# A change to a kernel

A Trainium2 kernel in Tile for eight cores. Each change is traced through the code before it is run; then its result is given, and at the end why.

## The inputs

From the reference program:

~~~python
kernel_name = 'mk_cond_seq_d2_seqx_r4_335717'
~~~

The reference program's inputs, by name, type and shape, before any split over the cores:

~~~text
x: bfloat16 [4, 512, 256]
cond_2048: bfloat16 [4, 512]
mask_BxSx1_fk1: bfloat16 [4, 512, 1]
mask_BxS_ff1: bfloat16 [4, 512]
L0_cond_ln_w: bfloat16 [256]
L0_cond_ln_b: bfloat16 [256]
L0_cond_Wq: bfloat16 [256, 256]
L0_cond_bq: bfloat16 [256]
L0_cond_Wk: bfloat16 [256, 256]
L0_cond_bk: bfloat16 [256]
L0_cond_Wv: bfloat16 [256, 256]
L0_cond_bv: bfloat16 [256]
L0_cond_W_emb: bfloat16 [512, 512]
L0_cond_b_emb: bfloat16 [512]
L0_cond_ln2_w: bfloat16 [256]
L0_cond_ln2_b: bfloat16 [256]
L0_cond_W_out: bfloat16 [256, 256]
L0_cond_b_out: bfloat16 [256]
L1_cond_norm_w: bfloat16 [256]
L1_cond_norm_b: bfloat16 [256]
L1_cond_q_w: bfloat16 [256, 256]
L1_cond_q_b: bfloat16 [256]
L1_cond_k_w: bfloat16 [256, 256]
L1_cond_k_b: bfloat16 [256]
L1_cond_v_w: bfloat16 [256, 256]
L1_cond_v_b: bfloat16 [256]
L1_cond_emb_w: bfloat16 [512, 512]
L1_cond_emb_b: bfloat16 [512]
L1_cond_sb_norm_w: bfloat16 [256]
L1_cond_sb_norm_b: bfloat16 [256]
L1_cond_out_w: bfloat16 [256, 256]
L1_cond_out_b: bfloat16 [256]
~~~

## The kernel

This version passes the check below. Lines that stand in the diff are not repeated here, as marked.

~~~python
import concourse.bass as bass
from concourse import mybir
from concourse.libnrt import CoreAddress, get_dma_mask_from_physical
from concourse.replica_groups import logical_to_physical_core_id
BF = mybir.dt.bfloat16
F32 = mybir.dt.float32
ACTF = mybir.ActivationFunctionType
# ... lines 8 to 20 stand in the diff
def _route(arm, rank):
    dst = _phys(arm, rank)
    a = CoreAddress.from_physical(dst)
    mask = get_dma_mask_from_physical(_phys(arm, arm.logical % 8), dst)
    return dict(pid=a.pnc, routing_id=a.rid, dma_engine_mask=mask)
def _to_rank0_total(arm):
    dst = _phys(arm, 0)
    return sum(bin(get_dma_mask_from_physical(_phys(arm, r), dst)).count("1") for r in range(8))
def kernel(tc, ins, outs):
    with tc.sbuf_pool(name="sb", bufs=1) as sb, tc.psum_pool(name="ps", bufs=1) as psp:
        _body(tc, ins, outs[0], sb, psp)
def _body(tc, ins, out, sb, psp):
    nc = tc.nc
    V, S, G, T = nc.vector, nc.scalar, nc.gpsimd, nc.tensor
# ... lines 35 to 425 stand in the diff
~~~

## The check

Each version is built for the chip and then run in the instruction-level simulator with its race detector on. The run must end, and the outputs must be finite and agree with the reference within bounds. A version can fail by a data race, a semaphore race, a deadlock, NaN or inf, wrong values, a read of memory that it has not written, or a refusal by the build. The simulator fills memory that was never written with NaN and refuses most reads of bytes that still belong to an earlier tile. Tile gives a tile its slot at its first write; tiles of one tag take their slots in the order in which the code first writes them, while other ready work may be reordered; a deadlock over slots is found when the kernel is built.

## Change 1, to the kernel above

~~~diff
--- before.py
+++ after.py
@@ -8,13 +8,13 @@
 ALU = mybir.AluOpType
 AX = mybir.AxisListType
 PAIR = ("core_a", "core_b")
-SHIFT = 64.0
+SHIFT = 40.0
 def input_shard_spec():
     return {
         "x": (PAIR, "hbm", None),
         "cond_2048": (PAIR, None),
-        "mask_BxSx1_fk1": (PAIR, None, None),
-        "mask_BxS_ff1": (PAIR, None),
+        "mask_BxSx1_fk1": (PAIR, "hbm", None),
+        "mask_BxS_ff1": (PAIR, "hbm"),
     }
 def _phys(arm, rank):
     return logical_to_physical_core_id(arm.logical - arm.logical % 8 + rank, arm.node_id_4)
@@ -35,391 +35,337 @@
     count = [0]
     def sbt(shape, dt, name):
         return sb.tile(shape, dt, name=name, tag=name)
-    def ps(bank, shape, dt=F32, banks=1):
+    def ps(bank, shape, dt=F32):
         count[0] += 1
         n = f"p{count[0]}"
         return psp.tile(shape, dt, name=n, tag=n, offset=bank * 2048)
-    xp0 = sbt([128, 2, 256], BF, "xp0")
-    xp1 = sbt([128, 2, 256], BF, "xp1")
+    eb = sbt([128, 2, 4], F32, "eb")
+    ap_ = sbt([128, 2, 128], BF, "ap")
+    xo1 = sbt([128, 514], BF, "xo1")
+    xp1 = sbt([128, 514], BF, "xp1")
     all0 = sbt([128, 8, 256], BF, "all0")
     all1 = sbt([128, 8, 256], BF, "all1")
+    def col(name, n=2):
+        t = sbt([128, n], BF, "c_" + name)
+        nc.sync.dma_start(out=t[:], in_=ins[name].rearrange("(c p) -> p c", p=128))
+        return t
+    def row(name, n=256):
+        t = sbt([1, n], BF, "r_" + name)
+        nc.sync.dma_start(out=t[:], in_=ins[name].rearrange("(o n) -> o n", o=1))
+        return t
+    def wt(name, k=2, n=256):
+        t = sbt([128, k, n], BF, "w_" + name)
+        nc.sync.dma_start(out=t[:], in_=ins[name].rearrange("(c p) n -> p c n", p=128))
+        return t
     x = sbt([128, 2, 256], BF, "x")
     nc.sync.dma_start(out=x[:], in_=ins["x"][0].rearrange("(t p) d -> p t d", p=128))
-    def col(eng, name, n=2):
-        t = sbt([128, n], BF, "c_" + name)
-        eng.dma_start(out=t[:], in_=ins[name].rearrange("(c p) -> p c", p=128))
-        return t
-    def row(eng, name, n=256):
-        t = sbt([1, n], BF, "r_" + name)
-        eng.dma_start(out=t[:], in_=ins[name].rearrange("(o n) -> o n", o=1))
-        return t
-    def wt(eng, name, k=2, n=256):
-        t = sbt([128, k, n], BF, "w_" + name)
-        eng.dma_start(out=t[:], in_=ins[name].rearrange("(c p) n -> p c n", p=128))
-        return t
-    lnw0 = col(nc.sync, "L0_cond_ln_w")
-    lnb0 = col(nc.sync, "L0_cond_ln_b")
-    wk0 = wt(nc.scalar, "L0_cond_Wk")
-    wq0 = wt(nc.scalar, "L0_cond_Wq")
-    wv0 = wt(nc.sync, "L0_cond_Wv")
-    bq0 = row(nc.sync, "L0_cond_bq")
-    bv0 = row(nc.sync, "L0_cond_bv")
-    V.memset(xp0[:], 0.0)
-    V.memset(xp1[:], 0.0)
-    V.memset(all0[:], 0.0)
-    V.memset(all1[:], 0.0)
-    off = nc.sync.partition_id() % 2 * 256
-    offo = 256 - off
-    mkc = sbt([128, 2, 4], BF, "mkc")
-    mkb = sbt([128, 512], BF, "mkb")
+    lnw0 = col("L0_cond_ln_w")
+    lnb0 = col("L0_cond_ln_b")
+    wk0 = wt("L0_cond_Wk")
     m0 = ins["mask_BxSx1_fk1"][0].rearrange("t o -> (t o)")
-    m1 = ins["mask_BxS_ff1"][0]
-    for i, o in enumerate((off, offo)):
-        nc.sync.dma_start(out=mkb[:, i * 256:(i + 1) * 256],
-                          in_=m0[bass.ds(o, 256)].rearrange("(o n) -> o n", o=1).partition_broadcast(128)
-                          if False else m0[bass.ds(o, 256)].rearrange("(o n) -> o n", o=1).broadcast_to([128, 256]))
-        nc.sync.dma_start(out=mkc[:, 0, 2 * i:2 * i + 2], in_=m0[bass.ds(o, 256)].rearrange("(t p) -> p t", p=128))
-        nc.sync.dma_start(out=mkc[:, 1, 2 * i:2 * i + 2], in_=m1[bass.ds(o, 256)].rearrange("(t p) -> p t", p=128))
+    mkb = sbt([128, 256], BF, "mkb")
+    nc.sync.dma_start(out=mkb[:], in_=m0.rearrange("(o n) -> o n", o=1).broadcast_to([128, 256]))
+    wq0 = wt("L0_cond_Wq")
+    bq0 = row("L0_cond_bq")
+    wv0 = wt("L0_cond_Wv")
+    bv0 = row("L0_cond_bv")
+    mkc0 = sbt([128, 2], BF, "mkc0")
+    nc.sync.dma_start(out=mkc0[:], in_=m0.rearrange("(t p) -> p t", p=128))
     cnd = sbt([128, 4], BF, "cnd")
-    G.dma_start(out=cnd[:], in_=ins["cond_2048"][0].rearrange("(c p) -> p c", p=128))
-    wemb0 = wt(G, "L0_cond_W_emb", 4, 512)
-    bemb0 = col(nc.sync, "L0_cond_b_emb", 4)
-    ln2w0 = col(nc.sync, "L0_cond_ln2_w")
-    ln2b0 = col(nc.sync, "L0_cond_ln2_b")
-    wout0 = wt(nc.sync, "L0_cond_W_out")
-    bout0 = row(nc.sync, "L0_cond_b_out")
-    lnw1 = col(nc.sync, "L1_cond_norm_w")
-    lnb1 = col(nc.sync, "L1_cond_norm_b")
-    wq1 = wt(nc.sync, "L1_cond_q_w")
-    wk1 = wt(nc.sync, "L1_cond_k_w")
-    qb1 = row(nc.sync, "L1_cond_q_b")
-    wv1 = wt(nc.sync, "L1_cond_v_w")
-    bv1 = row(nc.sync, "L1_cond_v_b")
-    wemb1 = wt(nc.sync, "L1_cond_emb_w", 4, 512)
-    bemb1 = col(nc.sync, "L1_cond_emb_b", 4)
-    ln2w1 = col(nc.sync, "L1_cond_sb_norm_w")
-    ln2b1 = col(nc.sync, "L1_cond_sb_norm_b")
-    wout1 = wt(nc.sync, "L1_cond_out_w")
-    bout1 = row(nc.sync, "L1_cond_out_b")
+    nc.sync.dma_start(out=cnd[:], in_=ins["cond_2048"][0].rearrange("(c p) -> p c", p=128))
+    wemb0 = wt("L0_cond_W_emb", 4, 512)
+    bemb0 = col("L0_cond_b_emb", 4)
+    ln2w0 = col("L0_cond_ln2_w")
+    ln2b0 = col("L0_cond_ln2_b")
+    wout0 = wt("L0_cond_W_out")
+    bout0 = row("L0_cond_b_out")
+    lnw1 = col("L1_cond_norm_w")
+    lnb1 = col("L1_cond_norm_b")
+    nc.sync.dma_start(out=xo1[:, 512:514], in_=ins["mask_BxS_ff1"][0].rearrange("(t p) -> p t", p=128))
+    wk1 = wt("L1_cond_k_w")
+    wq1 = wt("L1_cond_q_w")
+    qb1 = col("L1_cond_q_b")
+    wv1 = wt("L1_cond_v_w")
+    bv1 = row("L1_cond_v_b")
+    wout1 = wt("L1_cond_out_w")
+    bout1 = row("L1_cond_out_b")
+    bemb1 = col("L1_cond_emb_b", 4)
+    ln2w1 = col("L1_cond_sb_norm_w")
+    ln2b1 = col("L1_cond_sb_norm_b")
+    wemb1 = wt("L1_cond_emb_w", 4, 512)
     identf = sbt([128, 128], F32, "identf")
     ident = sbt([128, 128], BF, "ident")
     G.memset(identf[:], 0.0)
     G.affine_select(out=identf[:], in_=identf[:], compare_op=ALU.not_equal, fill=1.0, base=0,
                     pattern=[[-1, 128]], channel_multiplier=1)
-    G.tensor_copy(ident[:], identf[:])
-    ones = sbt([128, 256], BF, "ones")
-    G.memset(ones[:], 1.0)
-    eps = sbt([128, 1], F32, "eps")
-    G.memset(eps[:], 1e-5)
+    V.tensor_copy(ident[:], identf[:])
     bdm = sbt([128, 128], F32, "bdm")
-    abd = sbt([128, 2, 132], BF, "abd")
-    G.memset(bdm[:], 0.0)
-    G.memset(abd[:], 0.0)
+    bdb = sbt([128, 128], BF, "bdb")
+    ones = sbt([1, 128], BF, "ones")
+    zrow = sbt([1, 400], BF, "zrow")
+    shf = sbt([128, 1], F32, "shf")
+    V.memset(bdm[:], 0.0)
     for j in range(4):
-        G.memset(bdm[32 * j:32 * j + 32, 32 * j:32 * j + 32], 1.0)
-        G.memset(abd[32 * j:32 * j + 32, :, 128 + j:129 + j], 1.0)
-    ve0 = sbt([128, 4, 2, 129], BF, "ve0")
-    G.memset(ve0[:, :, :, 128:129], 1.0)
-    ve1 = sbt([128, 4, 16, 17], BF, "ve1")
-    G.memset(ve1[:, :, :, 16:17], 1.0)
-    one0 = sbt([128, 4], F32, "one0")
-    G.memset(one0[:], 0.0)
-    zrow = sbt([1, 400], BF, "zrow")
-    G.memset(zrow[:], 0.0)
-    for j in range(4):
-        G.memset(one0[32 * j:32 * j + 1, :], 1.0)
-    qrow = sbt([1, 16, 32], BF, "qrow")
-    G.memset(qrow[:], 0.0)
-    G.memset(qrow[:, :, 0:1], -SHIFT)
-    G.memset(qrow[:, :, 1:3], 1.0)
-    wqp = sbt([128, 2, 16, 32], BF, "wqp")
-    wkp = sbt([128, 2, 16, 32], BF, "wkp")
-    G.memset(wqp[:], 0.0)
-    G.memset(wkp[:], 0.0)
+        V.memset(bdm[32 * j:32 * j + 32, 32 * j:32 * j + 32], 1.0)
+    V.tensor_copy(bdb[:], bdm[:])
+    V.memset(ones[:], 1.0)
+    V.memset(zrow[:], 0.0)
+    V.memset(shf[:], -SHIFT)
+    par = sbt([128, 2], F32, "par")
+    for i in range(2):
+        V.tensor_reduce(par[:, i:i + 1], identf[:].rearrange("p (a b c) -> p a b c", a=4, b=2)[:, :, i, :],
+                        AX.XY, ALU.add)
     cc_cm = tc.collective(replica_groups=[list(range(8))],
-                          shared_outs=[xp0[:], xp1[:], all0[:], all1[:]], sems=4)
+                          shared_outs=[eb[:, 1, :], ap_[:], xp1[:], all0[:], all1[:]], sems=5)
     cc = cc_cm.__enter__()
     def exchange(dst, src, sem):
         for arm in tc.SwitchCoreId([mybir.EngineType.Pool], n=128):
-            cc.remote_dma(dst[:], src[:], remote_sem=cc.sems[sem], **_route(arm, (arm.logical % 8) ^ 1))
-        cc.wait_inc(cc.sems[sem], 16, acquire=[dst[:]])
-    mbc = sbt([128, 4], F32, "mbc")
-    V.tensor_scalar(mbc[:], mkc[:, 0, :], 1.0, 1e6, ALU.subtract, ALU.mult)
-    mbb = sbt([128, 512], F32, "mbb")
+            cc.remote_dma(dst, src, remote_sem=cc.sems[sem], **_route(arm, (arm.logical % 8) ^ 1))
+        cc.wait_inc(cc.sems[sem], 16, acquire=[dst])
+    def tof(c, n, name):
+        t = sbt([128, n], F32, name)
+        G.tensor_copy(t[:], c)
+        return t
+    lw0 = tof(lnw0[:], 2, "lw0")
+    lb0 = tof(lnb0[:], 2, "lb0")
+    def ln(dst, src, name):
+        st = sbt([128, 6], F32, name + "st")
+        mv = sbt([128, 2], F32, name + "mv")
+        rs = sbt([128, 1], F32, name + "rs")
+        V.bn_stats(st[:], src)
+        V.bn_aggr(mv[:], st[:])
+        G.tensor_scalar(rs[:], mv[:, 1:2], 1e-5, -0.5, ALU.add, ALU.pow)
+        V.tensor_scalar(dst, src, mv[:, 0:1], rs[:], ALU.subtract, ALU.mult)
+    def ln_T(srcs, w, b, dst, bank, nm):
+        h = sbt([128, 2, 256], BF, nm + "h")
+        p = ps(bank, [128, 2, 2, 128], BF)
+        for t in range(2):
+            ln(h[:, t, :], srcs[t], f"{nm}{t}")
+        for t in range(2):
+            for d in range(2):
+                T.transpose(p[:, t, d, :], h[:, t, d * 128:(d + 1) * 128], ident[:])
+            o = dst.rearrange("p (d n) -> p d n", d=2)
+            V.tensor_scalar(o[:, 0, t * 128:(t + 1) * 128], p[:, t, 0, :], w[:, 0:1], b[:, 0:1], ALU.mult, ALU.add)
+            S.activation(o[:, 1, t * 128:(t + 1) * 128], p[:, t, 1, :], ACTF.Identity, bias=b[:, 1:2],
+                         scale=w[:, 1:2])
+    xo0 = sbt([128, 512], BF, "xo0")
+    ln_T([x[:, 0, :], x[:, 1, :]], lw0, lb0, xo0[:], 0, "l0")
+    x0 = xo0[:].rearrange("p (d n) -> p d n", d=2)
+    def proj_T(p, w, xs, n=1):
+        for c in range(2):
+            for h in range(n):
+                for d in range(2):
+                    T.matmul(p[:, c, h * (256 // n):(h + 1) * (256 // n)], w[:, d, c * 128:(c + 1) * 128],
+                             xs[:, d, h * (256 // n):(h + 1) * (256 // n)], start=d == 0, stop=d == 1)
+    def proj_N(p, w, xs, brow):
+        for t in range(2):
+            for d in range(2):
+                T.matmul(p[:, t, :], xs[:, d, t * 128:(t + 1) * 128], w[:, d, :], start=d == 0, stop=False)
+            T.matmul(p[:, t, :], ones[:], brow[:], start=False, stop=True)
+    mbb = sbt([128, 256], F32, "mbb")
     G.tensor_scalar(mbb[:], mkb[:], 1.0, 1e6, ALU.subtract, ALU.mult)
-    mkf = sbt([128, 2, 4], F32, "mkf")
-    G.tensor_copy(mkf[:], mkc[:])
-    def ln_stats(srcs, name):
-        n = len(srcs)
-        st = sbt([128, n, 6], F32, name + "st")
-        mv = sbt([128, n, 2], F32, name + "mv")
-        rs = sbt([128, n], F32, name + "rs")
-        for i, s_ in enumerate(srcs):
-            V.bn_stats(st[:, i, :], s_)
-            V.bn_aggr(mv[:, i, :], st[:, i, :])
-        S.activation(rs[:], mv[:, :, 1], ACTF.Ln, bias=eps[:], scale=1.0)
-        S.activation(rs[:], rs[:], ACTF.Exp, scale=-0.5)
-        return mv, rs
-    def ln_apply(dst, src, mv, rs, i):
-        V.tensor_scalar(dst, src, mv[:, i, 0:1], rs[:, i:i + 1], ALU.subtract, ALU.mult)
-    def tocols(c, n, name):
-        t = sbt([128, n], F32, name)
-        G.tensor_copy(t[:], c[:])
-        return t
-    lw0 = tocols(lnw0, 2, "lw0")
-    lb0 = tocols(lnb0, 2, "lb0")
-    mv, rs = ln_stats([x[:, 0, :], x[:, 1, :]], "l0")
-    xh = sbt([128, 2, 256], BF, "xh")
-    for t in range(2):
-        ln_apply(xh[:, t, :], x[:, t, :], mv, rs, t)
-    xo0 = sbt([128, 2, 256], BF, "xo0")
-    def transposes(src, bank, evac):
-        p = ps(bank, [128, 2, 256], BF)
-        for d in range(2):
-            for t in range(2):
-                T.transpose(p[:, d, t * 128:(t + 1) * 128], src[:, t, d * 128:(d + 1) * 128], ident[:])
-        evac(p)
-    def evac_ln(dst, w, b):
-        def f(p):
-            V.tensor_scalar(dst[:, 0, :], p[:, 0, :], w[:, 0:1], b[:, 0:1], ALU.mult, ALU.add)
-            S.activation(dst[:, 1, :], p[:, 1, :], ACTF.Identity, bias=b[:, 1:2], scale=w[:, 1:2])
-        return f
-    transposes(xh, 0, evac_ln(xo0, lw0, lb0))
-    exchange(xp0, xo0, 0)
-    pkT = [ps(1, [128, 2, 256]), ps(2, [128, 2, 256])]
-    pk = [ps(3, [128, 2, 256]), ps(4, [128, 2, 256])]
-    pv = [ps(5, [128, 2, 256]), ps(6, [128, 2, 256])]
-    pq = ps(7, [128, 2, 256])
-    def proj_T(p, w, xs):
+    mk0 = tof(mkc0[:], 2, "mk0")
+    pkT = ps(1, [128, 2, 256])
+    pq = ps(2, [128, 2, 256])
+    pv = ps(3, [128, 2, 256])
+    proj_T(pkT, wk0, x0)
+    proj_N(pq, wq0, x0, bq0)
+    proj_N(pv, wv0, x0, bv0)
+    kT = sbt([128, 2, 256], F32, "kT")
+    kmx = sbt([128, 2], F32, "kmx")
+    ekT = sbt([128, 2, 256], BF, "ekT")
+    for c in range(2):
+        V.tensor_tensor_reduce(kT[:, c, :], pkT[:, c, :], mbb[:], 1.0, -3e38, ALU.add, ALU.max, kmx[:, c:c + 1])
+        V.tensor_scalar(eb[:, 0, c:c + 1], kmx[:, c:c + 1], -1.0, None, ALU.mult)
+        S.activation(ekT[:, c, :], kT[:, c, :], ACTF.Exp, bias=eb[:, 0, c:c + 1], scale=1.0,
+                     accum_out=eb[:, 0, 2 + c:3 + c])
+    exchange(eb[:, 1, :], eb[:, 0, :], 0)
+    pke = ps(4, [128, 2, 256], BF)
+    ke = sbt([128, 2, 256], BF, "ke")
+    for t in range(2):
         for c in range(2):
-            for d in range(2):
-                T.matmul(p[:, c, :], w[:, d, c * 128:(c + 1) * 128], xs[:, d, :], start=d == 0, stop=d == 1)
-    def proj_N(p, w, xs, brow, close=True):
-        for t in range(2):
-            for d in range(2):
-                T.matmul(p[:, t, :], xs[:, d, t * 128:(t + 1) * 128], w[:, d, :],
-                         start=d == 0, stop=close and brow is None and d == 1)
-            if brow is not None:
-                T.matmul(p[:, t, :], ones[0:1, 0:128], brow[:], start=False, stop=True)
-    proj_T(pkT[0], wk0, xo0)
-    proj_N(pq, wq0, xo0, bq0)
-    proj_N(pv[0], wv0, xo0, bv0)
-    proj_T(pkT[1], wk0, xp0)
-    proj_N(pv[1], wv0, xp0, bv0)
-    kmx = sbt([128, 2, 2], F32, "kmx")
-    junk = sbt([128, 256], F32, "junk")
-    for h in range(2):
-        for c in range(2):
-            V.tensor_tensor_reduce(junk[:], pkT[h][:, c, :], mbb[:, h * 256:(h + 1) * 256], 1.0, -3e38,
-                                   ALU.add, ALU.max, kmx[:, c, h:h + 1])
-    nkm = sbt([128, 2], F32, "nkm")
-    V.tensor_tensor(nkm[:], kmx[:, :, 0], kmx[:, :, 1], ALU.max)
-    dg = sbt([128, 2, 128], BF, "dg")
-    for c in range(2):
-        V.tensor_scalar(dg[:, c, :], ident[:], nkm[:, c:c + 1], -1.0, ALU.mult, ALU.mult)
-    ke = sbt([128, 4, 256], BF, "ke")
-    for h, xs in ((0, xo0), (1, xp0)):
-        for t in range(2):
-            for d in range(2):
-                T.matmul(pk[h][:, t, :], xs[:, d, t * 128:(t + 1) * 128], wk0[:, d, :], start=d == 0, stop=False)
-            for c in range(2):
-                T.matmul(pk[h][:, t, c * 128:(c + 1) * 128], ones[:, 0:128], dg[:, c, :], start=False, stop=c == 1)
-    for h in range(2):
-        for t in range(2):
-            i = 2 * h + t
-            S.activation(ke[:, i, :], pk[h][:, t, :], ACTF.Exp, bias=mbc[:, i:i + 1], scale=1.0)
-            V.tensor_scalar(ve0[:, i, :, 0:128], pv[h][:, t, :].rearrange("p (g l) -> p g l", g=2),
-                            mkf[:, 0, i:i + 1], None, ALU.mult)
+            T.transpose(pke[:, t, c * 128:(c + 1) * 128], ekT[:, c, t * 128:(t + 1) * 128], ident[:])
+    vv = sbt([128, 2, 256], BF, "vv")
+    for t in range(2):
+        S.activation(vv[:, t, :], pv[:, t, :], ACTF.Copy, scale=mk0[:, t:t + 1])
+    V.tensor_copy(ke[:, 0, :], pke[:, 0, :])
+    S.copy(ke[:, 1, :], pke[:, 1, :])
+    pa = ps(5, [128, 2, 128])
+    for g in range(2):
+        for t in range(2):
+            T.matmul(pa[:, g, :], ke[:, t, g * 128:(g + 1) * 128], vv[:, t, g * 128:(g + 1) * 128],
+                     start=t == 0, stop=t == 1)
+    ao = sbt([128, 2, 128], BF, "ao")
+    V.tensor_tensor(ao[:], pa[:], bdm[:].unsqueeze(1).broadcast_to([128, 2, 128]), ALU.mult)
+    exchange(ap_[:], ao[:], 1)
     qmx = sbt([128, 2, 8], F32, "qmx")
+    qs = sbt([128, 2, 8, 32], F32, "qs")
+    qe = sbt([128, 2, 256], BF, "qe")
     V.tensor_reduce(qmx[:].rearrange("p t h -> p (t h)"),
                     pq[:].rearrange("p t (h d) -> p (t h) d", d=32), AX.X, ALU.max)
-    qs = sbt([128, 2, 8, 32], F32, "qs")
     V.tensor_tensor(qs[:].rearrange("p t h d -> p (t h) d"), pq[:].rearrange("p t (h d) -> p (t h) d", d=32),
                     qmx[:].rearrange("p t h -> p (t h)").unsqueeze(2).broadcast_to([128, 16, 32]), ALU.subtract)
-    qe = sbt([128, 2, 256], BF, "qe")
     S.activation(qe[:], qs[:].rearrange("p t h d -> p t (h d)"), ACTF.Exp)
-    qT = sbt([128, 2, 256], BF, "qT")
-    def evac_copy(dst):
-        def f(p):
-            V.tensor_copy(dst[:, 0, :], p[:, 0, :])
-            S.copy(dst[:, 1, :], p[:, 1, :])
-        return f
-    transposes(qe, 0, evac_copy(qT))
-    pa = ps(1, [128, 2, 256])
-    rS = sbt([128, 2], F32, "rS")
+    pqe = ps(6, [128, 2, 256], BF)
+    qeT = sbt([128, 2, 256], BF, "qeT")
     for g in range(2):
-        for i in range(4):
-            T.matmul(pa[:, g, 0:129], ke[:, i, g * 128:(g + 1) * 128], ve0[:, i, g, :], start=i == 0, stop=i == 3)
-    V.reciprocal(rS[:], pa[:, :, 128])
+        for t in range(2):
+            T.transpose(pqe[:, g, t * 128:(t + 1) * 128], qe[:, t, g * 128:(g + 1) * 128], ident[:])
+    V.tensor_copy(qeT[:, 0, :], pqe[:, 0, :])
+    S.copy(qeT[:, 1, :], pqe[:, 1, :])
+    pqs = ps(7, [128, 2, 256])
+    qn = sbt([128, 2, 256], F32, "qn")
     for g in range(2):
-        V.scalar_tensor_tensor(abd[:, g, 0:128], pa[:, g, 0:128], rS[:, g:g + 1], bdm[:], ALU.mult, ALU.mult)
-    py = [ps(2, [128, 2, 256]), ps(3, [128, 2, 256])]
-    yn = sbt([128, 2, 256], F32, "yn")
-    rq = sbt([128, 2, 2, 4], F32, "rq")
-    for t in range(2):
-        for g in range(2):
-            T.matmul(py[t][:, g, 0:132], qT[:, g, t * 128:(t + 1) * 128], abd[:, g, :], start=True, stop=True)
-        V.reciprocal(rq[:, t], py[t][:, :, 128:132])
-        V.tensor_tensor(yn[:, t, :].rearrange("p (g h l) -> p g h l", g=2, h=4),
-                        py[t][:, :, 0:128].rearrange("p g (h l) -> p g h l", h=4),
-                        rq[:, t].unsqueeze(3).broadcast_to([128, 2, 4, 32]), ALU.mult)
-    cex = sbt([128, 4], F32, "cex")
-    S.activation(cex[:], cnd[:], ACTF.Exp, scale=-1.0)
-    V.tensor_scalar(cex[:], cex[:], 1.0, None, ALU.add)
-    V.reciprocal(cex[:], cex[:])
+        T.matmul(pqs[:, g, :], bdb[:], qeT[:, g, :], start=True, stop=True)
+        V.tensor_tensor(qn[:, g, :], qeT[:, g, :], pqs[:, g, :], ALU.divide)
+    ff = sbt([128, 2, 2], F32, "ff")
+    tot = sbt([128, 2], F32, "tot")
+    fs = sbt([128, 2, 2], F32, "fs")
+    V.tensor_tensor(tot[:], eb[:, 0, 0:2], eb[:, 1, 0:2], ALU.min)
+    V.tensor_tensor(ff[:], tot[:].unsqueeze(1).broadcast_to([128, 2, 2]), eb[:, :, 0:2], ALU.subtract)
+    S.activation(ff[:], ff[:], ACTF.Exp)
+    V.tensor_tensor(fs[:], ff[:], eb[:, :, 2:4], ALU.mult)
+    V.tensor_tensor(tot[:], fs[:, 0, :], fs[:, 1, :], ALU.add)
+    V.reciprocal(tot[:], tot[:])
+    V.tensor_tensor(fs[:], ff[:], tot[:].unsqueeze(1).broadcast_to([128, 2, 2]), ALU.mult)
+    qT = sbt([128, 2, 2, 256], BF, "qT")
+    for g in range(2):
+        V.tensor_scalar(qT[:, 0, g, :], qn[:, g, :], fs[:, 0, g:g + 1], None, ALU.mult)
+        S.activation(qT[:, 1, g, :], qn[:, g, :], ACTF.Copy, scale=fs[:, 1, g:g + 1])
+    cth = sbt([128, 4], F32, "cth")
     sc = sbt([128, 4], BF, "sc")
-    V.tensor_tensor(sc[:], cnd[:], cex[:], ALU.mult)
+    S.activation(cth[:], cnd[:], ACTF.Tanh, scale=0.5)
+    V.scalar_tensor_tensor(sc[:], cth[:], 1.0, cnd[:], ALU.add, ALU.mult)
     def cond(wemb, bemb, w2, b2, bank, nm):
         p = ps(bank, [128, 4])
         for c in range(4):
             for k in range(4):
                 T.matmul(p[:, c:c + 1], wemb[:, k, c * 128:(c + 1) * 128], sc[:, k:k + 1], start=k == 0, stop=k == 3)
         e = sbt([128, 4], F32, nm + "e")
-        V.tensor_tensor(e[:], p[:], bemb[:], ALU.add)
-        V.tensor_scalar(e[:, 0:2], e[:, 0:2], 1.0, None, ALU.add)
+        e1 = sbt([128, 2], F32, nm + "e1")
         AB = sbt([128, 4], F32, nm + "AB")
-        nAB = sbt([128, 4], F32, nm + "nAB")
-        V.tensor_tensor(AB[:, 0:2], e[:, 0:2], w2[:], ALU.mult)
-        V.tensor_tensor(AB[:, 2:4], e[:, 0:2], b2[:], ALU.mult)
-        V.tensor_tensor(AB[:, 2:4], AB[:, 2:4], e[:, 2:4], ALU.add)
-        V.tensor_scalar(nAB[:], AB[:], -1.0, None, ALU.mult)
-        return AB, nAB
-    AB0, nAB0 = cond(wemb0, bemb0, ln2w0, ln2b0, 4, "e0")
-    def style(zs, ntile, AB, nAB, wout, brow, bz, bo, nm):
-        w = ntile * 128
-        p = ps(bz, [128, 2, w], BF)
+        V.scalar_tensor_tensor(e[:], p[:], 0.5, bemb[:], ALU.mult, ALU.add)
+        G.tensor_scalar(e1[:], e[:, 0:2], 1.0, 0.5, ALU.add, ALU.mult)
+        G.tensor_tensor(AB[:, 0:2], e1[:], w2[:], ALU.mult)
+        G.tensor_tensor(e1[:], e1[:], b2[:], ALU.mult)
+        G.tensor_scalar(e[:, 2:4], e[:, 2:4], 0.5, None, ALU.mult)
+        G.tensor_tensor(AB[:, 2:4], e1[:], e[:, 2:4], ALU.add)
+        return AB
+    def style(y, AB, wout, brow, bz, bo, nm):
+        z = sbt([128, 256], BF, nm + "z")
+        ln(z[:], y, nm)
+        p = ps(bz, [128, 2, 128], BF)
         for d in range(2):
-            for t in range(ntile):
-                T.transpose(p[:, d, t * 128:(t + 1) * 128], zs[:, t, d * 128:(d + 1) * 128], ident[:])
-        u = sbt([128, 2, w], F32, nm + "u")
-        e = sbt([128, 2, w], F32, nm + "e")
-        hT = sbt([128, 2, w], BF, nm + "hT")
+            T.transpose(p[:, d, :], z[:, d * 128:(d + 1) * 128], ident[:])
+        u = sbt([128, 2, 128], F32, nm + "u")
+        th = sbt([128, 2, 128], F32, nm + "t")
+        hT = sbt([128, 2, 128], BF, nm + "hT")
         for d in range(2):
-            S.activation(e[:, d, :], p[:, d, :], ACTF.Exp, bias=nAB[:, 2 + d:3 + d], scale=nAB[:, d:d + 1])
+            S.activation(th[:, d, :], p[:, d, :], ACTF.Tanh, bias=AB[:, 2 + d:3 + d], scale=AB[:, d:d + 1])
             V.tensor_scalar(u[:, d, :], p[:, d, :], AB[:, d:d + 1], AB[:, 2 + d:3 + d], ALU.mult, ALU.add)
+        po = ps(bo, [128, 256])
+        T.matmul(po[:], ones[:], brow[:], start=True, stop=False)
+        V.scalar_tensor_tensor(hT[:], th[:], 1.0, u[:], ALU.add, ALU.mult)
         for d in range(2):
-            V.tensor_scalar(e[:, d, :], e[:, d, :], 1.0, None, ALU.add)
-            V.reciprocal(e[:, d, :], e[:, d, :])
-            V.tensor_tensor(hT[:, d, :], u[:, d, :], e[:, d, :], ALU.mult)
-        po = ps(bo, [128, ntile, 256])
-        for t in range(ntile):
-            T.matmul(po[:, t, :], ones[0:1, 0:128], brow[:], start=True, stop=False)
-            for d in range(2):
-                T.matmul(po[:, t, :], hT[:, d, t * 128:(t + 1) * 128], wout[:, d, :], start=False, stop=d == 1)
+            T.matmul(po[:], hT[:, d, :], wout[:, d, :], start=False, stop=d == 1)
         return po
-    mv, rs = ln_stats([yn[:, 0, :], yn[:, 1, :]], "l0b")
-    z = sbt([128, 2, 256], BF, "z0")
-    for t in range(2):
-        ln_apply(z[:, t, :], yn[:, t, :], mv, rs, t)
-    po = style(z, 2, AB0, nAB0, wout0, bout0, 0, 5, "s0")
+    AB0 = cond(wemb0, bemb0, ln2w0, ln2b0, 4, "e0")
+    py = [ps(0, [128, 2, 128]), ps(1, [128, 2, 128])]
+    for t in range(2):
+        T.matmul(py[t][:].rearrange("p g l -> p (g l)"), zrow[:, 0:128], zrow[:, 0:256], start=True, stop=False,
+                 skip_group_check=True)
+        for g in range(2):
+            T.matmul(py[t][:, g, :], qT[:, 0, g, t * 128:(t + 1) * 128], ao[:, g, :], start=False, stop=False,
+                     skip_group_check=True)
     x1 = sbt([128, 2, 256], F32, "x1")
     for t in range(2):
-        V.tensor_tensor(x1[:, t, :], po[:, t, :], x[:, t, :], ALU.add)
-    lw1 = tocols(lnw1, 2, "lw1")
-    lb1 = tocols(lnb1, 2, "lb1")
-    G.tensor_copy(wqp[:, :, :, 3:19], wq1[:].rearrange("p c (h l) -> p c h l", h=16))
-    G.tensor_copy(wkp[:, :, :, 3:19], wk1[:].rearrange("p c (h l) -> p c h l", h=16))
-    G.tensor_copy(qrow[:, :, 3:19], qb1[:].rearrange("p (h l) -> p h l", h=16))
-    AB1, nAB1 = cond(wemb1, bemb1, ln2w1, ln2b1, 6, "e1")
-    pqc = ps(6, [128, 4])
-    for t in range(4):
-        T.matmul(pqc[:, t:t + 1], qrow[:].rearrange("p h l -> p (h l)")[:, t * 128:(t + 1) * 128], ones[0:1, 0:1],
-                 start=True, stop=True)
-    qcol = sbt([128, 4], F32, "qcol")
-    V.tensor_copy(qcol[:], pqc[:])
-    mv, rs = ln_stats([x1[:, 0, :], x1[:, 1, :]], "l1")
-    xh1 = sbt([128, 2, 256], BF, "xh1")
-    for t in range(2):
-        ln_apply(xh1[:, t, :], x1[:, t, :], mv, rs, t)
-    xo1 = sbt([128, 2, 256], BF, "xo1")
-    transposes(xh1, 0, evac_ln(xo1, lw1, lb1))
-    exchange(xp1, xo1, 1)
-    pm = ps(1, [128, 2])
-    for d in range(2):
-        for t in range(2):
-            T.matmul(pm[:, d:d + 1], xh1[:, t, d * 128:(d + 1) * 128], ones[:, 0:1], start=t == 0, stop=t == 1)
-    mc = sbt([128, 2], BF, "mc")
-    mcf = sbt([128, 2], F32, "mcf")
-    V.scalar_tensor_tensor(mcf[:], pm[:], 1.0 / 256, lw1[:], ALU.mult, ALU.mult)
-    V.tensor_tensor(mc[:], mcf[:], lb1[:], ALU.add)
-    wkpf = wkp[:].rearrange("p c h l -> p c (h l)")
-    wqpf = wqp[:].rearrange("p c h l -> p c (h l)")
-    pkc = ps(1, [128, 4])
-    for t in range(4):
-        for d in range(2):
-            T.matmul(pkc[:, t:t + 1], wkpf[:, d, t * 128:(t + 1) * 128], mc[:, d:d + 1], start=d == 0, stop=d == 1)
-    kadd = sbt([128, 4], F32, "kadd")
-    V.tensor_tensor(kadd[:], one0[:], pkc[:], ALU.subtract)
-    qp = [sbt([128, 256], BF, f"qp{t}") for t in range(4)]
-    kp = [[sbt([128, 256], BF, f"kp{h}{t}") for t in range(4)] for h in range(2)]
-    def proj_pad(w, xs, banks, dst, colv):
-        for j, b in enumerate(banks):
-            p = ps(b, [128, 2, 256])
-            for c in range(2):
-                t = 2 * j + c
-                for d in range(2):
-                    T.matmul(p[:, c, :], w[:, d, t * 128:(t + 1) * 128], xs[:, d, :], start=d == 0, stop=d == 1)
-            for c in range(2):
-                t = 2 * j + c
-                if c == 0:
-                    V.tensor_scalar(dst[t][:], p[:, c, :], colv[:, t:t + 1], None, ALU.add)
-                else:
-                    S.activation(dst[t][:], p[:, c, :], ACTF.Identity, bias=colv[:, t:t + 1], scale=1.0)
-    def proj_v1(h, xs, bank):
+        for g in range(2):
+            T.matmul(py[t][:, g, :], qT[:, 1, g, t * 128:(t + 1) * 128], ap_[:, g, :], start=False, stop=True,
+                     skip_group_check=True)
+    for t in range(2):
+        po = style(py[t][:].rearrange("p g l -> p (g l)"), AB0, wout0, bout0, 2 + t, 5 + t, f"s0{t}")
+        V.tensor_tensor(x1[:, t, :], po[:], x[:, t, :], ALU.add)
+    lw1 = tof(lnw1[:], 2, "lw1")
+    lb1 = tof(lnb1[:], 2, "lb1")
+    qbp = sbt([128, 2, 2], F32, "qbp")
+    for c in range(2):
+        for i in range(2):
+            G.tensor_tensor(qbp[:, c, i:i + 1], qb1[:, c:c + 1], par[:, i:i + 1], ALU.mult)
+    AB1 = cond(wemb1, bemb1, ln2w1, ln2b1, 7, "e1")
+    ve1 = sbt([128, 4, 16, 17], BF, "ve1")
+    ln_T([x1[:, 0, :], x1[:, 1, :]], lw1, lb1, xo1[:, 0:512], 0, "l1")
+    exchange(xp1[:], xo1[:], 2)
+    qp = sbt([128, 2, 2, 256], BF, "qp")
+    kp = [sbt([128, 2, 256], BF, f"kp{h}") for h in range(2)]
+    mk1 = sbt([128, 4], F32, "mk1")
+    xs1 = [t[:, 0:512].rearrange("p (d n) -> p d n", d=2) for t in (xo1, xp1)]
+    def proj_k(h, bank):
         p = ps(bank, [128, 2, 256])
-        proj_N(p, wv1, xs, bv1)
+        proj_T(p, wk1, xs1[h])
+        for c in range(2):
+            if h == 0 and c == 1:
+                S.copy(kp[h][:, c, :], p[:, c, :])
+            else:
+                V.tensor_copy(kp[h][:, c, :], p[:, c, :])
+    def proj_v(h, bank):
+        src = (xo1, xp1)[h]
+        G.tensor_copy(mk1[:, 2 * h:2 * h + 2], src[:, 512:514])
+        G.tensor_copy(ve1[:, 2 * h:2 * h + 2, :, 16], src[:, 512:514].unsqueeze(2).broadcast_to([128, 2, 16]))
+        p = ps(bank, [128, 2, 256])
+        proj_N(p, wv1, xs1[h], bv1)
         for t in range(2):
             V.tensor_scalar(ve1[:, 2 * h + t, :, 0:16], p[:, t, :].rearrange("p (h l) -> p h l", h=16),
-                            mkf[:, 1, 2 * h + t:2 * h + t + 1], None, ALU.mult)
-    proj_pad(wqpf, xo1, (2, 3), qp, qcol)
-    proj_pad(wkpf, xo1, (4, 5), kp[0], kadd)
-    proj_v1(0, xo1, 6)
-    proj_pad(wkpf, xp1, (1, 1), kp[1], kadd)
-    proj_v1(1, xp1, 1)
+                            mk1[:, 2 * h + t:2 * h + t + 1], None, ALU.mult)
+    pq1 = ps(2, [128, 2, 256])
+    proj_k(0, 1)
+    proj_T(pq1, wq1, xs1[0])
+    for c in range(2):
+        V.tensor_scalar(qp[:, c, 0, :], pq1[:, c, :], par[:, 0:1], qbp[:, c, 0:1], ALU.mult, ALU.add)
+        S.activation(qp[:, c, 1, :], pq1[:, c, :], ACTF.Identity, bias=qbp[:, c, 1:2], scale=par[:, 1:2])
+    proj_v(0, 3)
+    proj_k(1, 4)
+    proj_v(1, 4)
     fin = [sbt([128, 256], BF, f"fin{n}") for n in range(2)]
     group = [0]
     for nt in range(2):
         yb = ps(nt, [128, 16, 17])
         T.matmul(yb[:].rearrange("p h l -> p (h l)"), zrow[:, 0:128], zrow[:, 0:272], start=True, stop=False,
                  skip_group_check=True)
-        units = [(kh, tp, g) for kh in range(2) for tp in range(2) for g in range(4)]
+        units = [(kh, c, g) for kh in range(2) for c in range(2) for g in range(4)]
         for u0 in range(0, 16, 3):
             us = units[u0:u0 + 3]
             n = len(us)
             p = ps(2 + 3 * (group[0] % 2), [128, 3, 2, 2, 128])
             P = sb.tile([128, 3, 2, 2, 128], BF, name=f"P{group[0]}", tag="P", bufs=3)
             group[0] += 1
-            for ti in range(2):
-                for mt in range(2):
-                    for s_, (kh, tp, g) in enumerate(us):
-                        t = 2 * tp + ti
-                        T.matmul(p[:, s_, ti, mt, :], kp[kh][t][32 * g:32 * g + 32, mt * 128:(mt + 1) * 128],
-                                 qp[t][32 * g:32 * g + 32, nt * 128:(nt + 1) * 128], start=True, stop=True,
-                                 tile_position=(32 * g, 0))
-            S.activation(P[:, 0:n], p[:, 0:n], ACTF.Exp)
-            for s_, (kh, tp, g) in enumerate(us):
-                for ti in range(2):
-                    h = 4 * (2 * tp + ti) + g
+            for mt in range(2):
+                for s_, (kh, c, g) in enumerate(us):
+                    T.matmul(p[:, s_, mt, :, :], kp[kh][32 * g:32 * g + 32, c, mt * 128:(mt + 1) * 128],
+                             qp[32 * g:32 * g + 32, c, :, nt * 128:(nt + 1) * 128], start=True, stop=True,
+                             tile_position=(32 * g, 0))
+            S.activation(P[:, 0:n], p[:, 0:n], ACTF.Exp, bias=shf[:], scale=1.0)
+            for s_, (kh, c, g) in enumerate(us):
+                for i in range(2):
+                    h = 8 * c + 2 * g + i
                     for mt in range(2):
-                        T.matmul(yb[:, h, :], P[:, s_, ti, mt, :], ve1[:, 2 * kh + mt, h, :], start=False,
+                        T.matmul(yb[:, h, :], P[:, s_, mt, i, :], ve1[:, 2 * kh + mt, h, :], start=False,
                                  stop=kh == 1 and mt == 1, skip_group_check=True)
         ry = sbt([128, 16], F32, f"ry{nt}")
         V.reciprocal(ry[:], yb[:, :, 16])
-        y1 = sbt([128, 1, 256], F32, f"y1{nt}")
-        V.tensor_tensor(y1[:, 0, :].rearrange("p (h l) -> p h l", h=16), yb[:, :, 0:16],
+        y1 = sbt([128, 256], F32, f"y1{nt}")
+        V.tensor_tensor(y1[:].rearrange("p (h l) -> p h l", h=16), yb[:, :, 0:16],
                         ry[:].unsqueeze(2).broadcast_to([128, 16, 16]), ALU.mult)
-        mv, rs = ln_stats([y1[:, 0, :]], f"l1b{nt}")
-        z1 = sbt([128, 1, 256], BF, f"z1{nt}")
-        ln_apply(z1[:, 0, :], y1[:, 0, :], mv, rs, 0)
-        po = style(z1, 1, AB1, nAB1, wout1, bout1, nt, nt, f"s1{nt}")
-        V.tensor_tensor(fin[nt][:], po[:, 0, :], x1[:, nt, :], ALU.add)
+        po = style(y1[:], AB1, wout1, bout1, nt, nt, f"s1{nt}")
+        V.tensor_tensor(fin[nt][:], po[:], x1[:, nt, :], ALU.add)
         dst = (all0, all1)[nt]
         for arm in tc.SwitchCoreId([mybir.EngineType.Pool], n=128):
             rank = arm.logical % 8
-            cc.remote_dma(dst[:, rank, :], fin[nt][:], remote_sem=cc.sems[2 + nt], **_route(arm, 0))
+            cc.remote_dma(dst[:, rank, :], fin[nt][:], remote_sem=cc.sems[3 + nt], **_route(arm, 0))
             if rank == 0:
-                cc.wait_inc(cc.sems[2 + nt], _to_rank0_total(arm), acquire=[dst[:]])
+                cc.wait_inc(cc.sems[3 + nt], _to_rank0_total(arm), acquire=[dst[:]])
     cc_cm.__exit__(None, None, None)
     ov = out.rearrange("b (h t p) d -> t p (b h) d", h=2, t=2)
-    for nt in range(2):
-        nc.sync.dma_start(out=ov[nt], in_=(all0, all1)[nt][:])
+    pid = nc.sync.partition_id()
+    with tc.If(pid == 0):
+        for nt in range(2):
+            nc.sync.dma_start(out=ov[nt], in_=(all0, all1)[nt][:])
~~~

### Trace

1. The diff in order.
 - SHIFT goes from 64 to 40. Both masks are now sharded over "hbm".
 - `ps` loses its `banks` argument, which the old body never used.
 - New tiles: `eb`, `ap_`, `xo1`/`xp1` [128,514], `bdb`, `shf`, `par`.
 - The xp0/xp1/all0/all1 memsets go. `shared_outs` becomes `eb[:,1,:]`, `ap_`, `xp1`, `all0`, `all1`, with `sems=5`.
 - `ln` now uses `G.tensor_scalar` with pow.
 - Layer 0 exchanges statistics (sem 0) and the attention matrix (sem 1) instead of activations.
 - Layer 1 exchanges `xo1` with its mask columns (sem 2). Final gathers use sems 3 and 4.
 - Sigmoid becomes Tanh. Heads are separated by parity with `par`.
 - The output DMA is placed under `tc.If(pid == 0)`.

2. Mask shards. `x` was already on (PAIR, "hbm"), giving each core 256 tokens. Now m0 is [256] and `broadcast_to([128, 256])` matches mkb. mkc0 is [128,2], and `xo1[:, 512:514]` takes the local mask1. The partner's mask arrives inside xp1, so both halves are sourced.

3. Who writes `eb` before the exchange? `eb[:,0,0:2]` is written by the V multiply and `eb[:,0,2:4]` by accum_out, for both c. The send covers all four columns. `eb[:,1,:]` is written only by the partner, and `acquire=[dst]` names it. Later `eb[:,:,0:2]` reads both halves after the wait. The shared view is a slice of the tile `eb`. Could the partner's DMA arrive before this core's slot is assigned? Every pool is bufs=1 with a distinct tag, so the slot belongs to nobody else. No earlier tile occupies it.

4. Removed memsets on shared outputs. `all0` on a nonzero core is never written now, and the old output DMA read it on every core. The new If restricts that read to pid 0. Rank 0 receives dst[:,rank,:] for ranks 0..7, each waited for by `_to_rank0_total`. The check is on logical rank, while `pid == 0` is partition_id; with logical base 0 and rank 0 these agree. The old `partition_id() % 2` selected the half by the same numbering. For eight cores this leaves one writer of out. The out tensor is written as a whole by core 0, and the rearrangement still has (b h)=8.

5. Semaphore counts. sems 0,1,2 are each used by one exchange with one wait of 16; 3 and 4 each by one gather. Indices 0..4 fit `sems=5`. Each receiving buffer is written once, so no reuse race arises.

6. Layer 0 arithmetic. kT = k + mask bias, max per channel, exponentials with bias −max. Channels lie on partitions, so the accumulated sum is per channel over 256 local tokens. `eb[:,0,0:2]` = −max, tot = min of −max values = −global max, ff = exp(tot − (−max_h)) = exp(max_h − globalmax), at most 1. fs = ff/sum(ff·S). qT[:,h,g,:] scales channel rows of q by fs; ao rows are channels of k. So y = q·(fs_own·ao_own + fs_peer·ap), which is the global softmax. Channel c of chunk g lies on partition p for both. The mask is applied to v by `mk0`.
 A fully masked shard on one core: kT≈−1e6, max ≈ −1e6, ff underflows to zero: finite.

7. q softmax: qe exp over head groups of 32, transposed, then `bdb` sums each 32-block and divides. That equals normalising per head. `V.tensor_tensor(qn, qeT, pqs, ALU.divide)` has one PSUM input. Legal.

8. accum_out into fp32 with a bf16 out: does `tensor_tensor_reduce` write fp32? Yes: kT and kmx are F32. The engine computes in fp32.

9. GpSimd operands. `tof`, mbb, rs, `e1`, `qbp` are SBUF tiles. `p` in `cond` is PSUM but read only by V. `G.tensor_scalar(e1...)` takes e from SBUF. `G.tensor_tensor(..., par[:, i:i+1])` is SBUF. No PSUM touch. var+1e-5 is positive, so pow −0.5 is finite.

10. Transposes' PSUM: p [128,2,2,128] BF is 1024 bytes, one bank. pke and pqe are the same. Transpose bits do not accumulate, as the Trainium skill's PSUM page states for 2-byte transposes, so four in a bank are safe. pkT, pq, pv fill banks 1, 2, 3 at 2048 bytes.

11. Bank reuse. Bank 0: l0, py[0], l1's p, yb0, then style nt=0 p and po. py[0] is read by `ln` in style. po for t=0 in bank 5, after pa. Bank 4: pke, then cond e0, then proj_k/proj_v. Bank 7: pqs, cond e1. In the score loop p is [128,3,2,2,128] F32 = 6144 bytes: banks 2-4 and 5-7. For nt=0 yb is bank 0; nt=1 bank 1. Style with bz=bo=nt: p transposes [128,2,128] BF then `po` in the same bank as yb. Are three tiles at one offset refused? Each releases after its last reader: yb's readers end at y1, p's at th/u. But `po`'s first write, `T.matmul(po[:], ones, brow, start=True)`, follows the activation and u reads in code order. It depends on p's release, no cycle.

12. py accumulation: zrow opens the bank with start=True over 256 columns, setting bits. Then start=False matmuls for own and peer add. py[0] and py[1] are in different banks. qT (bf16) with ao (bf16) rows match 128 partitions. Shapes: lhsT [128,128], rhs [128,128].
 The peer matmuls wait on ap_. Bank 1 previously held pkT, read by tensor_tensor_reduce: released.

13. Is there a deadlock by ordering? Pool carries exchange 1's wait early, before G work such as `e1`, `qbp`. Its partner's send of ao depends on V/S/T and on earlier Pool work (rs, mk0, mbb), all issued before. exchange 0's wait on Pool precedes exchange 1's send on Pool; each core's sends precede its waits. Does anything before the send of exchange 1 need Pool work after it? vv needs mk0, made earlier; bdm is V. No.
 For exchange 2, xo1's activations need AB0 and rs from Pool, listed earlier.

14. Layer 1 parity. `par` = sum of identf over blocks: reshape a=4,b=2,c=16, slice b=i gives [128,4,16], reduced over XY. par[p,i]=1 if (p//16)%2==i. qp[:,c,i] keeps only 16 channels of parity i; kp whole 32-row group times it gives head 8c+2g+i: channel 128c+32g+16i is head 8c+2g+i. Correct. Bias: qbp = qb·par. The dropped k bias is the constant per query, as before.
 Scores matmul rhs `qp[32g:32g+32, c, :, nt*128..]` is [32,2,128], 256 columns; output p[:,s,mt,:,:] 256 fp32 = 1 KiB, s spans 2 KiB = one bank. But different row tiles g for different s write different banks? units us hold consecutive (c,g): s=0,1,2 have distinct banks, and within a bank both mt use one g. So the row-tile collision the Trainium skill's PSUM page warns about does not arise. Last trip: 16 units, u0=15, n=1; P[:,0:1] only is read.

15. Softmax shift: exp(s−40) versus an earlier shift of 64 with the mean-centred k. The old code subtracted mean-token k through `kadd`; now there is no centring. Does raw s exceed 128 or fall below −47 for whole rows? Input scales are left out. Numerator and denominator share the shift, so only overflow or total underflow would show; fp32 covers s from about −47 to 128.

16. `ve1` ones column becomes the mask itself, column 16 = mask, where the old code had `G.memset(ve1[:, :, :, 16:17], 1.0)`, unmasked denominator. For layer 1 the old denominator summed all keys with v masked; the new one sums masked keys only. In the old code, layer 1 mkf multiplied v only and exp took no mask bias. So where mask1 holds zeros the quotient differs by a factor per head and query. Does the factor vanish? y1 then goes to LayerNorm over 256 channels of 16 heads; the factor differs per head, so it is not removed exactly. Old layer 0 likewise had denominator 1s with mbc masking k. Mask content is drawn by `setup_float32`, unseen. With all-ones masks both agree.
 The factor per head is roughly the reciprocal of the kept fraction, common to heads when attention is flat, and LayerNorm cancels a common factor. What remains is the variation between heads.

17. Tanh form: silu(c)=0.5c(1+tanh(c/2)); sc=2silu, `e` = 0.5·p + bemb. AB halved: e1=(e+1)/2, AB=½(...). th=tanh(u/2) with AB half-scaled: u_half(1+tanh(u_half)) = silu. Correct.

18. Space: growth is small and several tiles vanish (wqp, wkp, qrow, xh).

19. Forecast: synchronisation, banks and coverage close. The riskiest numerical item is the masked denominator of step 16, which depends on the drawn mask and is softened by LayerNorm; all-ones masks or a near-common factor keep it within bounds. The riskiest new access is `eb[:,1,:]`, closed by `acquire=[dst]`. A pass is somewhat likelier than wrong values.

Verdict before the run: it passes the check (chance of passing: 63 in 100).

### Result

The version was refused by the build.

~~~text
AssertionError: tensor_scalar on nc.gpsimd: op0=add and op1=pow must each be one of bypass, add, subtract, mult, max, min, is_equal, is_gt, is_ge, is_le, is_lt, the Pool engine's TENSOR_SCALAR op set (neuron-cc: NCC_IXCG966 "Instruction engine check failed (Pool)"; a bit-vector op pair is a Vector-engine-only form there, NCC_IBIR766). not_equal and the bit-vector ops run on nc.vector.tensor_scalar; divide, pow, mod and abs_max on neither engine's tensor_scalar
~~~

## Trying a fix

The message names a `tensor_scalar` on `nc.gpsimd` with op0=add and op1=pow, and lists the Pool engine's allowed operations, which lack pow. The only printed line of that form is `G.tensor_scalar(rs[:], mv[:, 1:2], 1e-5, -0.5, ALU.add, ALU.pow)` in `ln`, which change 1 introduced in place of the `Ln` and `Exp` activations. The build meets it at the first call of `ln`, inside `ln_T` for layer 0. Step 9 checked only that the value is finite. Moving the line to `V` is no cure, because the message excludes pow on either engine's `tensor_scalar`. A repair has to supply (var + 1e-5) to the power -0.5 by accepted operations: the add stays on Pool, and ScalarE takes exp(-0.5 ln). All layer norms share `ln`, so one edit covers them. No other printed `tensor_scalar` uses pow or divide; the one `ALU.divide` belongs to a `V.tensor_tensor`.

~~~diff
--- before.py
+++ after.py
@@ -135,5 +135,7 @@
         V.bn_stats(st[:], src)
         V.bn_aggr(mv[:], st[:])
-        G.tensor_scalar(rs[:], mv[:, 1:2], 1e-5, -0.5, ALU.add, ALU.pow)
+        G.tensor_scalar(rs[:], mv[:, 1:2], 1e-5, None, ALU.add)
+        S.activation(rs[:], rs[:], ACTF.Ln)
+        S.activation(rs[:], rs[:], ACTF.Exp, scale=-0.5)
         V.tensor_scalar(dst, src, mv[:, 0:1], rs[:], ALU.subtract, ALU.mult)
     def ln_T(srcs, w, b, dst, bank, nm):
~~~

Add is in the Pool set, and the two activations are the form that the passing kernel used, so this refusal goes. The variance plus 1e-5 is positive, so `Ln` is finite, and `rs` needs no new tile. The refusal came early, so later lines are untested: `ALU.divide` in `V.tensor_tensor`, and the uncentred scores with a shift of 40. These weigh more than the patched lines. Chance of passing: 60 in 100.

The patched version stopped with an error in the simulator.

~~~text
concourse.bass_interp.WorkerFailure: Worker process crashed during simulation: 2 (exit code 1), 3 (exit code 1), 4 (exit code 1), 5 (exit code 1), 6 (exit code 1)
Worker 2 raised NotImplementedError: DVE TensorTensor wait:S[PE_88]>=43 out=[dt.float32@qn_552_set:[[512, 128], [1, 256]]] in=[dt.bfloat16@qeT_544_set:[[512, 128], [1, 256]], dt.float32@p8_551_set:[[512, 128], [1, 256]]] op=AluOpType.divide  update:S[DVE_88]++1 layer=timed_kernel: divide has no VectorE implementation on trn2 (neuron-cc rejects it); use GpSimd
(The other workers' errors are in this exception's `raised`, and on stderr.)
~~~

### A second try, on top of the first

The first fault is gone: the build finished and the simulator ran past the layer 0 norm. A second fault that it hid now shows. Worker 2 stops at a DVE TensorTensor with op divide, out `qn`, inputs `qeT` and the PSUM tile `p8`; counting the `ps` calls from `l0` makes `pqs` the eighth. This is `V.tensor_tensor(qn[:, g, :], qeT[:, g, :], pqs[:, g, :], ALU.divide)`, a line of change 1. Step 7 called it legal after counting PSUM inputs only. The message offers GpSimd, but Pool has no access to PSUM, so moving the line alone would fail. A repair can supply the quotient on VectorE: a reciprocal of `pqs` into `qn`, then a multiply by `qeT`. That avoids another tile for a copied sum. No other printed line uses divide. The texts of workers 3 to 6 are not shown.

~~~diff
--- before.py
+++ after.py
@@ -220,5 +220,6 @@
     for g in range(2):
         T.matmul(pqs[:, g, :], bdb[:], qeT[:, g, :], start=True, stop=True)
-        V.tensor_tensor(qn[:, g, :], qeT[:, g, :], pqs[:, g, :], ALU.divide)
+        V.reciprocal(qn[:, g, :], pqs[:, g, :])
+        V.tensor_tensor(qn[:, g, :], qeT[:, g, :], qn[:, g, :], ALU.mult)
     ff = sbt([128, 2, 2], F32, "ff")
     tot = sbt([128, 2], F32, "tot")
~~~

Reciprocal from PSUM and multiply on VectorE are forms that the passing kernel used, and `qn` is read and written at the same elements. Each block of 32 holds exp(0) = 1 at its maximum, so the sum is never zero. No tile or bank is added. Everything after this line is unrun: the shared exchanges, `Copy` with a column scale, the masked denominator and the uncentred scores with shift 40 carry the remaining risk. Chance of passing: 72 in 100.

The patched version passed the check.

The pass confirms that the patch cures both faults for the check; it was not run on a chip. It gives up the root's move off ScalarE and adds a VectorE operation per `g`. The first forecast's "form that the passing kernel used" fits only `Exp`; that kernel's `Ln` had `bias=eps[:]`. In the second, "Everything after this line is unrun" lists the shared exchanges, yet `exchange(eb[:, 1, :], eb[:, 0, :], 0)` and `exchange(ap_[:], ao[:], 1)` stand before it. So does a `Copy` with a column scale, in the line that writes `vv`. The first try's "Step 9 checked only that the value is finite" is also too strong, since step 9 counted `rs` among the SBUF tiles as well.

## Why change 1 failed

Two rules decide the case, both taken from the messages. Pool's `tensor_scalar` accepts only a fixed set of operations, and a power is outside it on either engine. VectorE has no divide between two tensors on trn2. The second rule cannot be met by moving the line, since Pool cannot reach PSUM, as the Trainium skill's PSUM page states.

Before the change the root came from `ACTF.Ln` and `ACTF.Exp` on ScalarE, and each quotient from `V.reciprocal` followed by a multiply, so neither operation arose.

On a chip. The build refuses this version, so no program exists and nothing reaches a chip.

The trace in hindsight. Step 9 went wrong. It ended "var+1e-5 is positive, so pow −0.5 is finite", having tested memory and value but not whether the Pool engine's `tensor_scalar` accepts `ALU.pow`. The printed diff showed a new op pair replacing `ACTF.Ln` and `ACTF.Exp`, while every other Pool `tensor_scalar` uses add, subtract or mult.

Step 7 went wrong in the same way. It called `ALU.divide` on `tensor_tensor` legal after counting only PSUM inputs, and the second run stopped there. The old body's `V.reciprocal` before each multiply showed the accepted form.

Step 13 let Pool carry each exchange's wait. By default `wait_inc` only declares a count, and later accesses of the acquired buffer wait. Step 3's "Every pool is bufs=1 with a distinct tag" overlooks the score tiles, which share `tag="P"` with `bufs=3`; `eb` is not affected by that.

The masked denominator of step 16 and the uncentred scores of step 15 stand unchanged in the patched version, which passed, so neither breaks the bounds of this check.

To carry over. When a change brings in a new operation, check that the engine's instruction of that form implements it, apart from operand memory and value range: pow is outside `tensor_scalar` on Pool and VectorE, and divide is outside VectorE's `tensor_tensor`.
